# A change to a kernel

A Trainium2 kernel in raw Bass for eight cores. Each change is traced through the code before it is run; then its result is given, and at the end why.

## The inputs

From the reference program:

~~~python
kernel_name = 'mk_vit_tower_cls_d4_tok_img1024_r4_60f518'
~~~

The reference program's inputs, by name, type and shape, before any split over the cores:

~~~text
x: float32 [4, 5, 128, 128]
cls_tok: float32 [1, 1, 256]
L0_tok_W: float32 [320, 256]
L0_tok_gamma: float32 [256]
L0_attn_WQ: float32 [1024, 256]
L0_attn_bQ: float32 [1024]
L0_attn_WK: float32 [1024, 256]
L0_attn_bK: float32 [1024]
L0_attn_WV: float32 [1024, 256]
L0_attn_bV: float32 [1024]
L0_attn_WO: float32 [256, 1024]
L0_attn_bO: float32 [256]
L0_attn_Wg: float32 [1024, 256]
L0_attn_bg: float32 [1024]
L0_attn_alpha_logit: float32 [16, 64]
L0_attn_ln_gamma: float32 [256]
L0_attn_ln_beta: float32 [256]
L0_ffn_w1_shared: float32 [256, 1024]
L0_ffn_w2_shared: float32 [1024, 256]
L0_ffn_w1_routed: float32 [8, 256, 1024]
L0_ffn_w2_routed: float32 [8, 1024, 256]
L0_ffn_w_router: float32 [256, 8]
L1_attn_W_qkv: float32 [3072, 256]
L1_attn_b_qkv: float32 [3072]
L1_attn_W_o: float32 [256, 1024]
L1_attn_b_o: float32 [256]
L1_ffn_Wg: float32 [16, 256]
L1_ffn_W1: float32 [16, 256, 256]
L1_ffn_b1: float32 [16, 256]
L1_ffn_W2: float32 [16, 256, 256]
L1_ffn_b2: float32 [16, 256]
L1_ffn_W3: float32 [16, 256, 256]
L1_ffn_b3: float32 [16, 256]
L2_attn_Wq: float32 [256, 256]
L2_attn_Wk: float32 [256, 256]
L2_attn_Wv: float32 [256, 256]
L2_ffn_classifier_weight: float32 [40, 256]
L2_ffn_e_score_correction_bias: float32 [40]
L2_ffn_gate_up_proj: float32 [40, 256, 256]
L2_ffn_down_proj: float32 [32, 256, 128]
L3_attn_W_in: float32 [256, 1024]
L3_attn_W_delta: float32 [512, 512]
L3_attn_b_delta: float32 [512]
L3_attn_W_B: float32 [512, 16]
L3_attn_W_C: float32 [512, 16]
L3_attn_A_log: float32 [512, 16]
L3_attn_D_param: float32 [512]
L3_attn_W_out: float32 [512, 256]
L3_ffn_gate_w: float32 [8, 256]
L3_ffn_gate_b: float32 [8]
L3_ffn_w1: float32 [8, 1024, 256]
L3_ffn_b1: float32 [8, 1024]
L3_ffn_w2: float32 [8, 256, 1024]
L3_ffn_b2: float32 [8, 256]
~~~

## The kernel

This version passes the check below. Parts that the changes do not touch are left out, as marked.

~~~python
from contextlib import ExitStack
import numpy as np
import concourse.bass as bass
from concourse import mybir
P = 128
D = 256
C = D // P
CORES = 8
B = 4
N = 257
T = N + 1
OWN = 130
PRE = N - OWN
# ... lines 14 to 28 left out
DI, NS, KT = 512, 16, 4
class Ffn:
    def __init__(self, name, units, mt, gated, experts, rows, top, width, ahead, lag, lead, up_load, dn_load, loads_first):
# ... lines 32 to 39 left out
        self.bank_slots = 4 if width <= OWN else 2
# ... lines 41 to 46 left out
FFNS = [Ffn("f0", 9, 8, False, 8, 9, 2, T, 1, 0, 0, 1, 1, 9), Ffn("f1", 16, 2, True, 16, 16, 4, T, 3, 7, 4, 2, 4, 10),
        Ffn("f2", 32, 1, True, 40, 33, 6, T, 5, 13, 7, 4, 8, 10), Ffn("f3", 8, 8, False, 8, 8, 1, OWN, 1, 0, 0, 1, 1, 8)]
def columns(*parts):
    at, table = 0, {}
    for n, w in parts:
        table[n] = (at, at + w)
        at += w
    return table, at
CONSTS, CONST_W = columns(("ident", P), ("headones", P), ("causal", SCW),
                          ("hide_key", 2 * P), ("hide_query", 2 * P), ("unpad", 2 * 64), ("block16", QUADS * 16), ("k_one", 1), ("first", C * OWN), ("carry", 1), ("late", 1))
# ... lines 57 to 63 left out
LOADS += [("a3_in", 0, 2048), ("a3_delta", 0, 2048), ("a3_bcout", 0, 128 + 1024)] + FFNS[3].loads()
# ... lines 65 to 71 left out
def build(nc, dram, out):
# ... lines 73 to 79 left out
    with ctx:
# ... lines 81 to 83 left out
        def sem(name):
            if name not in sems:
                assert len(sems) < 157, sorted(sems)
                sems[name] = ctx.enter_context(nc.semaphore(name))
            return sems[name]
        HT = sb("HT", [P, C, T])
        HO = sb("HO", [P, C, OWN])
# ... lines 91 to 107 left out
        class Arena:
            def __init__(self, at):
                self.at = at
            def take(self, name, *shape, dtype=f32, rows=P):
                t = nc.alloc_sbuf_tensor_at(name, [P] + list(shape), dtype, offset=region + 4 * self.at)
                self.at += (int(np.prod(shape)) + 7) // 8 * 8
                assert region + 4 * self.at <= nc.sbuf_usable_end, (name, self.at)
                return t[tuple([slice(0, rows)] + [slice(None)] * len(shape))]
        ps = ctx.enter_context(nc.psum_tensor("ps", [P, 8, BANK], f32))
# ... lines 117 to 133 left out
        def parts(w):
            return [slice(0, w // 2), slice(w // 2, w)] if w > OWN else [slice(0, w)]
        def keep_clock(pe, n, x=mean_mat, bank=7):
            for _ in range(n):
                pe.matmul(ps[:, bank, 0:P], x, x, start=True, stop=True)
        class Norm:
# ... lines 140 to 150 left out
            def pe(self, pe):
# ... lines 152 to 156 left out
                keep_clock(pe, 2)
# ... lines 158 to 162 left out
                keep_clock(pe, 6)
            def act(self, act, between=None):
# ... lines 165 to 170 left out
                for i, c in self.parts:
                    act.wait_ge(sem("ln_var"), self.n + i)
                    act.activation(SQ[:, 0, c], ps[:, 2 + i, 0:c.stop - c.start], ACT.Ln, bias=epsc[:, self.eps:self.eps + 1], scale=self.scale).then_inc(sem("ln_log"), 1)
# ... lines 174 to 195 left out
        def ready_table(act, func):
            act.activation(epsc[:, 4:5], epsc[:, 0:1], func)
        low = Arena(0)
        xs = [low.take(f"xs{x}", C, T, dtype=fr) for x in ("hi", "lo")]
        weights_at = low.at
# ... lines 201 to 226 left out
        def tok_pe(pe):
            pe.wait_ge(sem("tok_zero"), 1)
            keep_clock(pe, 19)
# ... lines 230 to 259 left out
        attn = ar.at
# ... lines 261 to 275 left out
        def a0_pe(pe):
            n0.pe(pe)
            pe.wait_ge(sem("const_in"), 16)
            keep_clock(pe, 3)
# ... lines 280 to 334 left out
            def mix(n):
                pe.wait_ge(sem("pair_vsb"), n + 1)
                if n == HP - 1:
                    keep_clock(pe, 10)
# ... lines 339 to 346 left out
            def output(n):
                if n == HP - 1:
                    keep_clock(pe, 4)
                pe.wait_ge(sem("pair_og"), n + 1)
                for d in range(C):
                    mm = pe.matmul(ps[:, 3 + 3 * d, 0:N], raw("a0", n)[:, 1024 + d * P:1024 + (d + 1) * P], og0, start=True, stop=True)
                mm.then_inc(sem("pair_y"), 1)
            project(0)
            keep_clock(pe, 5, bank=6)
            scores(0)
            project(1)
            for n in range(HP):
# ... lines 359 to 361 left out
                output(n)
                if n + 2 < HP:
                    project(n + 2)
        def decay_act(act):
            act.wait_ge(sem("ln_eps"), 4)
            ready_table(act, ACT.Ln)
# ... lines 368 to 370 left out
            act.activation(lga[:, 2, :], lga[:, 1, :], ACT.Ln, bias=1.0).then_inc(sem("a0_lga"), 1)
# ... lines 372 to 388 left out
        def a0_act(act):
# ... lines 390 to 398 left out
            for i, c in n0.parts:
                act.activation(rs0[:, 0, c], ps[:, 2 + i, 0:c.stop - c.start], ACT.Ln, bias=epsc[:, 0:1]).then_inc(sem("a0_log"), 1)
# ... lines 401 to 409 left out
            for n in range(HP):
# ... lines 411 to 415 left out
                act.activation(g0[n % 2], ps[:, 2, 0:N], ACT.Silu, bias=w[:, 1283:1284]).then_inc(sem("a0_vg"), 1)
# ... lines 417 to 420 left out
            ready_table(act, ACT.Ln)
        def a0_dve(dve):
# ... lines 423 to 473 left out
            def gate(n):
                g = g0[n % 2]
                dve.wait_ge(sem("a0_last"), n + 1)
                dve.tensor_tensor(lastv, vl0[:, n % 2:n % 2 + 1], ps[:, 3, 0:1], ALU.mult).then_inc(sem("a0_lastv"), 1)
                dve.wait_ge(sem("pair_o"), n + 1)
                dve.wait_ge(sem("a0_vg"), n + 1)
                dve.tensor_tensor(og0[:, 0:N - 1], ps[:, 6, 0:N - 1], g[:, 0:N - 1], ALU.mult)
                dve.wait_ge(sem("a0_lastv"), n + 1)
                dve.scalar_tensor_tensor(og0[:, N - 1:N], ps[:, 6, N - 1:N], lastv, g[:, N - 1:N], ALU.add, ALU.mult).then_inc(sem("pair_og"), 1)
# ... lines 483 to 494 left out
            for n in range(HP):
                gate(n)
# ... lines 497 to 521 left out
        class Layer:
# ... lines 523 to 540 left out
            def sem(self, n):
                return sem(f"ff_{n}")
            def total(self, n):
                f, p = self.f, self.p
                every, plain, split = f.units * f.groups, not f.gated, f.split
                return {"xs": len(parts(f.width)) * split, "wuhi": every * split, "wu": every * split, "wdhi": f.units * f.dn_parts * split, "wd": f.units * f.dn_parts * split,
                        "hps": every, "sig": every, "raw": every * f.gated, "raws": f.units * f.gated,
                        "hi": (f.units if f.gated else every) * split, "hid": (f.units if f.gated else every) * split, "out": f.units, "taken": f.units * plain,
                        "added": f.units if plain else 1, "logits": 1, "cw": 1, "cwps": 1, "cwt": 1, "rows_out": 16,
                        **{f"rows{i}": 16 * (i < len(self.chunks)) for i in range(4)},
                        "shifted": p in ("f0", "f2"), "prob": p != "f3", "zero": 2 * (p == "f2")}[n]
            def at(self, n, v):
                return self.sem(n), sum(x.total(n) for x in Layer.all[:self.index]) + v
            def wait(self, eng, n, v):
                if v > 0:
                    eng.wait_ge(*self.at(n, v))
            def done(self):
                return self.at("added", self.total("added"))
# ... lines 559 to 747 left out
        class Gated(Layer):
            def place(self, ar):
# ... lines 750 to 757 left out
                assert al.at <= floor
# ... lines 759 to 771 left out
            def pe(self, pe):
# ... lines 773 to 775 left out
                for s in self.steps_range():
                    o = s - f.lag - 2
                    for g in range(f.groups):
# ... lines 779 to 785 left out
                        if g == 0 and 0 <= o < f.units:
                            if s > f.units:
                                self.wait(pe, "raw", f.units * f.groups)
                                keep_clock(pe, 1 if s < f.units + f.lag - f.lead + 2 else 0, bank=0)
                            self.output(pe, o)
                keep_clock(pe, 4, bank=0)
            def output(self, pe, o):
                f, w = self.f, self.f.width
                self.wait(pe, "wd", o + 1)
                self.wait(pe, "hid", o + 1)
                if o == 0:
                    self.wait(pe, "cwt", 1)
                if self.p == "f1" and o == 0:
                    for d in range(C):
                        pe.matmul(ps[:, 4 + d, 0:w], vec("f1_b2")[0:16, d * P:(d + 1) * P], self.cwt, start=True, stop=False)
                fresh, final = o == 0 and self.p != "f1", o == f.units - 1
                for d in range(C):
                    for m in range(f.mt):
                        mm = split3(pe, ps[:, 4 + d, 0:w], [x[:, m * D + d * P:m * D + (d + 1) * P] for x in self.wd[o % len(self.wd)]],
                                    [x[:, m, :] for x in self.hid[o % 3]], fresh and m == 0, final and m == f.mt - 1)
                mm.then_inc(self.sem("out"), 1)
            def act(self, act):
# ... lines 808 to 810 left out
                for s in self.steps_range():
                    v, r = s - f.lag + f.lead, s - f.lag
                    if s == f.units:
                        ready_table(act, ACT.Ln)
                    for g in range(f.groups):
                        if s < f.units:
# ... lines 817 to 820 left out
                            act.activation(self.sig[G % 2], self.bank(G, 0), ACT.Silu, bias=bias).then_inc(self.sem("sig"), 1)
# ... lines 822 to 879 left out
        class Plain(Layer):
# ... lines 881 to 906 left out
            def pe(self, pe):
# ... lines 908 to 949 left out
                if f.split:
                    keep_clock(pe, 11, bank=0)
            def act(self, act):
# ... lines 953 to 956 left out
                for u in range(f.units):
                    for g in range(f.groups):
                        G = u * f.groups + g
                        self.wait(act, "hps", G + 1)
                        if f.split:
                            self.wait(act, "hid", G - 2)
                            act.activation(self.raw[G % 3], self.bank_pair(G), ACT.Silu).then_inc(self.sem("sig"), 1)
# ... lines 964 to 974 left out
                if f.split:
                    ready_table(act, ACT.Ln)
# ... lines 977 to 1055 left out
        def a1_pe(pe):
# ... lines 1057 to 1086 left out
            def mix(n):
                pe.wait_ge(sem("pair_added"), HP + 1 + n + 1)
                if n == HP - 1:
                    keep_clock(pe, 7)
# ... lines 1091 to 1096 left out
            def output(n):
                if n == HP - 1:
                    keep_clock(pe, 4)
                pe.wait_ge(sem("pair_og"), HP + n + 1)
                for d in range(C):
                    mm = pe.matmul(ps[:, 3 + 3 * d, 0:N], raw("a1", n)[:, 768 + d * P:768 + (d + 1) * P], og1, start=True, stop=True)
                mm.then_inc(sem("pair_y"), 1)
# ... lines 1104 to 1107 left out
            for n in range(HP):
# ... lines 1109 to 1111 left out
                output(n)
# ... lines 1113 to 1232 left out
        def a2_pe(pe):
# ... lines 1234 to 1264 left out
            def score(n, bank):
# ... lines 1266 to 1275 left out
                if n >= 2:
                    keep_clock(pe, 2, bank=bank)
# ... lines 1278 to 1344 left out
            keep_clock(pe, 4, bank=2)
            final(1)
            keep_clock(pe, 10, bank=2)
        def a2_act(act):
# ... lines 1349 to 1381 left out
            take(QUADS - 1)
            b = FINAL2[1]
            act.wait_ge(sem("a2_f"), 2)
            act.activation(rc2[1], ps[:, b + 1, 0:N], ACT.Ln).then_inc(sem("a2_ln"), 1)
            act.wait_ge(sem("a2_ln"), 1)
            act.activation(rc2[1], rc2[1], ACT.Exp, scale=-1.0).then_inc(sem("a2_inv"), 1)
        def a2_dve(dve):
            n2.dve(dve)
            def taken_values():
                dve.wait_ge(sem("a2_vps"), 1)
                dve.wait_ge(sem("a2_zero"), 4)
                for t in range(2):
                    dve.tensor_copy(vt2[:, t, :, 0:ONE], ps[:, 0, t * D:(t + 1) * D].rearrange("p (h x) -> p h x", x=16))
                own_head = ident[0:HEADS, 0:HEADS]
                dve.tensor_copy(vr2[:, :, ONE], own_head)
                dve.tensor_tensor(vr2[:, :, 0:ONE], ps[0:HEADS, 1, 0:D].rearrange("p (h x) -> p h x", x=16), spread(own_head, 16), ALU.mult).then_inc(sem("a2_vsb"), 1)
            def last_token(j):
                dve.wait_ge(sem("a2_qk"), j + 1)
                heads = const("block16")[:, j * HEADS:(j + 1) * HEADS]
                dve.tensor_scalar(qlx2[:, j], spread(heads[:, H4 * j:H4 * (j + 1)], 32), q2[j][:, N - 1:N], None, ALU.mult)
                dve.tensor_scalar(kl2[:, j], heads, k2[j][:, N - 1:N], None, ALU.mult).then_inc(sem("a2_ql"), 1)
            def maxima(n, bank):
                if n == LAST:
                    dve.wait_ge(sem("a2_sl"), 1)
                    dve.tensor_reduce(ml2, ps[:, bank:bank + QUADS, 0:N], AX.X, ALU.max, negate=True).then_inc(sem("a2_ml"), 1)
                    return
                dve.wait_ge(sem("a2_s"), n + 1)
                dve.tensor_reduce(nmx2[:, n // 2, n % 2, :, ONE], ps[:, bank:bank + H4, 0:N], AX.X, ALU.max, negate=True).then_inc(sem("a2_m"), 1)
            def lowered(j):
                dve.wait_ge(sem("a2_ql"), j + 1)
                dve.wait_ge(sem("a2_ml"), 1)
                dve.scalar_tensor_tensor(q2[j][:, N - 1:N], const("k_one"), ml2[:, j:j + 1], q2[j][:, N - 1:N], ALU.mult, ALU.add)
                dve.wait_ge(sem("a2_t"), j + 1)
                dve.tensor_tensor(q2[j][:, 0:N - 1], q2[j][:, 0:N - 1], ps[:, 4 + j, 0:N - 1], ALU.add).then_inc(sem("a2_qm"), 1)
            def add(c):
                b = FINAL2[c]
                dve.wait_ge(sem("a2_f"), c + 1)
                if c == 0:
                    dve.reciprocal(rc2[0], ps[:, b + 1, 0:N]).then_inc(sem("a2_rc"), 1)
                dve.wait_ge(sem(("a2_rc", "a2_inv")[c]), 1)
                dve.tensor_tensor(zo2[c], ps[:, b, 0:N], rc2[c], ALU.mult).then_inc(sem("a2_zo"), 1)
                dve.wait_ge(sem("a2_zo"), c + 1)
                dve.tensor_tensor(HT[:, c, 0:N], HT[:, c, 0:N], zo2[c], ALU.add).then_inc(sem("a2_taken"), 1)
            taken_values()
            last_token(0)
            for n, (which, bank) in enumerate(PHASE1):
                maxima(which, bank)
                if n < 3:
                    last_token(n + 1)
            for j in range(QUADS):
                lowered(j)
            for k in range(f2.f.ahead):
                f2.low_up(dve, k, 0)
            add(0)
            add(1)
        def a2_pool(pool):
            pool.wait_ge(*f1.done())
            pool.memset(vt2[:, :, :, ONE:32], 0.0).then_inc(sem("a2_zero"), 1)
            pool.wait_ge(sem("a2_zero"), 1)
            pool.memset(vt2[:, :, :, ONE], 1.0).then_inc(sem("a2_zero"), 1)
            pool.memset(vr2, 0.0).then_inc(sem("a2_zero"), 1)
            pool.memset(nmx2, 0.0).then_inc(sem("a2_zero"), 1)
        h_a2 = (sem("a2_taken"), 2)
        f2 = Gated(FFNS[2], HT, h_a2)
        XP = XN2
        n3 = Norm(HT, XP, f2.done())
        ar = Arena(a3_floor)
        SCAN = N - 1
        PAIRS = NS // 2
        STEPS = KT * PAIRS
        u3, r3, d3 = ar.take("u3", KT, N), ar.take("r3", KT, OWN), ar.take("d3", KT, N)
        ab3, du3 = ar.take("ab3", KT, N), ar.take("du3", KT, N)
        y3 = [ar.take(f"y3{i}", OWN) for i in range(KT)]
        a3c, a3e = ar.take("a3c", KT * NS), ar.take("a3e", KT * NS)
        b03, h03, bt3 = ar.take("b03", NS), ar.take("h03", KT, NS), ar.take("bt3", 2, NS)
        dg3 = ar.take("dg3", 2, NS, P)
        dt3 = [ar.take(f"dt3{i}", 2, P) for i in range(2)]
        ct3 = ar.take("ct3", OWN)
        c3 = ar.take("c3", NS, OWN)
        dA3 = [ar.take(f"dA3{i}", 2, SCAN) for i in range(6)]
# ... lines 1462 to 1468 stand in the diff
        win3 = raw("a3_in").rearrange("p (k m) -> p k m", m=2 * DI)
        wde3 = raw("a3_delta").rearrange("p (k m) -> p k m", m=DI)
# ... lines 1471 to 1487 stand in the diff
            pe.wait_ge(*n3.done())
            loaded(pe, "a3_in")
            for m in range(KT):
# ... lines 1491 to 1497 stand in the diff
            def delta(m):
                if m:
                    pe.wait_ge(sem("a3_dt"), m)
                for k in range(KT):
                    if m == 0:
                        pe.wait_ge(sem("a3_u"), k + 1)
                    mm = pe.matmul(delta_out, wde3[:, k, m * P:(m + 1) * P], u3[:, k, :], start=(k == 0), stop=(k == KT - 1))
                mm.then_inc(sem("a3_deps"), 1)
# ... lines 1506 to 1517 stand in the diff
            def spread_c(j):
                pe.wait_ge(sem("a3_ct"), 1)
                if j >= 2:
                    pe.wait_ge(sem("a3_cact"), j - 1)
                for i in range(2):
                    n = 2 * j + i
                    mm = pe.matmul(c_out(j)[:, i * OWN:(i + 1) * OWN], ident[:, n:n + 1].broadcast_to([P, P]), ct3, start=True, stop=True)
                mm.then_inc(sem("a3_cps"), 1)
            def turn_du(ct):
                pe.wait_ge(sem("a3_du"), ct + 1)
                for t in range(2):
                    mm = pe.transpose(dt_out[:, t * P:(t + 1) * P], du3[:, ct, 1 + t * P:1 + (t + 1) * P], ident)
                mm.then_inc(sem("a3_dtps"), 1)
            def inputs(q):
                ct, j = q // PAIRS, q % PAIRS
                if j == 0:
                    pe.wait_ge(sem("a3_dt"), ct + 1)
                if ct == 0:
                    if j < DG_LOW:
# ... lines 1537 to 1544 stand in the diff
                    mm = pe.matmul(state_in(q)[:, :, t * P:(t + 1) * P], dt3[ct % 2][:, t, :], dg3[:, t, 2 * j:2 * j + 2, :], start=True, stop=True)
                mm.then_inc(sem("a3_dbu"), 1)
# ... lines 1547 to 1554 stand in the diff
                pe.wait_ge(*((sem("a3_hl"), 1) if final else (sem("a3_hc"), q + 1)))
                rows = 1 if j % 2 and not final else 2
                for i in range(rows):
# ... lines 1558 to 1564 stand in the diff
            loaded(pe, "a3_delta")
# ... lines 1566 to 1573 stand in the diff
            inputs(3)
            for j in range(C_AHEAD):
                spread_c(j)
            delta(1)
            for q in range(STEPS + SUM_LAG - 1):
                if q % PAIRS == (4 if q < PAIRS else 3) and q < STEPS - PAIRS:
                    turn_du(q // PAIRS + 1)
                if q + BC_AHEAD < STEPS:
                    inputs(q + BC_AHEAD)
                if q < PAIRS - C_AHEAD:
# ... lines 1584 to 1596 stand in the diff
            for d in range(C):
                output(KT - 1, d)
        def a3_act(act):
            n3.act(act)
            act.wait_ge(sem("ln_log"), n3.n + 1)
            act.activation(rs3, SQ[:, 0, 0:OWN], ACT.Exp, scale=-0.5).then_inc(sem("a3_rs"), 1)
            act.activation(a3e, vec("A_log"), ACT.Exp).then_inc(sem("a3_ae"), 1)
# ... lines 1604 to 1612 stand in the diff
                act.wait_ge(sem("a3_deps"), m + 1)
                act.activation(e, delta_out, ACT.Abs, bias=b).then_inc(sem("a3_abs"), 1)
                if m:
                    act.activation(d3[:, m, :], delta_out, ACT.Relu, bias=b).then_inc(sem("a3_pre"), 1)
                act.wait_ge(sem("a3_abs"), m + 1)
                act.activation(e, e, ACT.Exp, scale=-1.0).then_inc(sem("a3_sp"), 1)
                act.wait_ge(sem("a3_sp"), 2 * m + 1)
                act.activation(e, e, ACT.Ln, bias=1.0).then_inc(sem("a3_sp"), 1)
            def decays(q):
                ct, j = q // PAIRS, q % PAIRS
                act.wait_ge(sem("a3_delta"), ct + 1)
                if q >= DA:
                    act.wait_ge(sem("a3_scan"), q - DA + 1)
                for i in range(2):
                    col = ct * NS + 2 * j + i
                    e = act.activation(dA3[q % DA][:, i, :], d3[:, ct, 1:N], ACT.Exp, scale=a3c[:, col:col + 1])
                e.then_inc(sem("a3_da"), 1)
            def take_turned(ct):
                act.wait_ge(sem("a3_dtps"), ct + 1)
                if ct >= 2:
                    act.wait_ge(sem("a3_dbu"), PAIRS * (ct - 1))
                act.copy(dt3[ct % 2], dt_out.rearrange("p (t d) -> p t d", d=P)).then_inc(sem("a3_dt"), 1)
            def take_c(j):
                act.wait_ge(sem("a3_cps"), j + 1)
                act.copy(c3[:, 2 * j:2 * j + 2, :], c_out(j).rearrange("p (n t) -> p n t", t=OWN)).then_inc(sem("a3_cact"), 1)
            softplus(0)
            act.wait_ge(sem("a3_a"), 1)
            C_WITH = {3: [0], 4: [1], 5: [2, 3], 6: [4, 5], 7: [6, 7]}
            for q in range(STEPS):
                ct, j = q // PAIRS, q % PAIRS
                decays(q)
                if q == 0:
                    take_turned(0)
                for c in C_WITH.get(q, []):
                    take_c(c)
                if ct + 1 < KT and j == (4 if ct == 0 else 1):
# ... lines 1649 to 1654 stand in the diff
            dve.wait_ge(sem("ln_sq"), n3.n + 1)
            dve.tensor_copy(XN[:, :, 0:OWN], XC[:, :, 0:OWN]).then_inc(sem("a3_xp"), 1)
            dve.wait_ge(sem("a3_xp"), 1)
            dve.copy_predicated(XC[:, :, own], first, XN[:, :, 0:OWN]).then_inc(sem("a3_xp"), 1)
            dve.wait_ge(sem("ln_rstd"), n3.n)
            dve.wait_ge(sem("a3_xp"), 2)
            dve.tensor_tensor(XP[:, :, 0:PRE], XC[:, :, 0:PRE], over(SQ[:, 1, 0:PRE], C), ALU.mult).then_inc(sem("ln_out"), 1)
            dve.wait_ge(sem("ln_rstd"), n3.n + 1)
            dve.wait_ge(sem("a3_rs"), 1)
            dve.wait_ge(sem("ln_out"), n3.n)
            dve.copy_predicated(SQ[:, 1, own], first[:, 0, :], rs3).then_inc(sem("a3_xp"), 1)
            dve.wait_ge(sem("a3_xp"), 3)
            dve.tensor_tensor(XP[:, :, own], XC[:, :, own], over(SQ[:, 1, own], C), ALU.mult).then_inc(sem("ln_out"), 1)
            dve.tensor_copy(HO[:, :, :], HT[:, :, own]).then_inc(sem("a3_ho"), 1)
            dve.wait_ge(sem("a3_ho"), 1)
            dve.copy_predicated(HO[:, :, :], first, HT[:, :, 0:OWN]).then_inc(sem("a3_ho"), 1)
            for ct in range(KT):
                dve.tensor_scalar(dD3[:, ct, :], ident, vec("D_param")[:, ct:ct + 1], None, ALU.mult).then_inc(sem("a3_dD"), 1)
            dve.wait_ge(sem("a3_ae"), 1)
            dve.tensor_scalar(a3c, a3e, -1.0, None, ALU.mult).then_inc(sem("a3_a"), 1)
            dve.memset(ct3, 0.0).then_inc(sem("a3_ctz"), 1)
            def softplus(m):
                dve.wait_ge(sem("a3_pre"), m + 1)
                dve.wait_ge(sem("a3_sp"), 2 * m + 2)
                dve.tensor_tensor(d3[:, m, :], d3[:, m, :], ab3[:, m, :], ALU.add).then_inc(sem("a3_delta"), 1)
            def first_values(m):
                dve.wait_ge(sem("a3_b0"), 1)
                dve.wait_ge(sem("a3_du"), m + 1)
                dve.tensor_scalar(h03[:, m, :], b03, du3[:, m, 0:1], None, ALU.mult).then_inc(sem("a3_h0"), 1)
            def diagonals(j):
                n = slice(2 * j, 2 * j + 2)
                dve.scalar_tensor_tensor(dg3[:, 0, n, :], over(ident, 2), const("late"), spread(bt_out[0][:, n], P), ALU.mult, ALU.mult).then_inc(sem("a3_dg_low"), 1)
                dve.tensor_tensor(dg3[:, 1, n, :], over(ident, 2), spread(bt_out[1][:, n], P), ALU.mult).then_inc(sem("a3_dg_low"), 1)
            def scan(q):
                ct, j = q // PAIRS, q % PAIRS
                dve.wait_ge(sem("a3_da"), q + 1)
                dve.wait_ge(sem("a3_dbu"), q + 1)
                if j == 0:
                    dve.wait_ge(sem("a3_h0"), ct + 1)
                if q >= HB:
                    dve.wait_ge(sem("a3_tot"), q - HB + 1)
                for i in range(2):
                    n = 2 * j + i
                    ins = dve.tensor_tensor_scan(hb3[q % HB][:, i, :], dA3[q % DA][:, i, :], state_in(q)[:, i, :], h03[:, ct, n:n + 1], ALU.mult, ALU.add)
                ins.then_inc(sem("a3_scan"), 1)
            def finish(ct):
                dve.wait_ge(sem("a3_tot"), PAIRS * (ct + 1))
                dve.wait_ge(sem("a3_r"), KT)
# ... lines 1703 to 1718 stand in the diff
                if q == 1:
                    dve.wait_ge(sem("a3_ctps"), 1)
                    dve.wait_ge(sem("a3_ctz"), 1)
                    dve.tensor_copy(ct3[0:NS, :], ct_out).then_inc(sem("a3_ct"), 1)
                if ct + 1 < KT:
                    if j == (4 if ct == 0 else 2):
                        softplus(ct + 1)
                    if q == 4:
                        dve.wait_ge(sem("a3_delta"), 2)
# ... lines 1728 to 1735 stand in the diff
            dve.tensor_tensor(h[:, :, kept], h[:, :, kept], c3[:, 2 * PAIRS - 2:2 * PAIRS, :], ALU.mult).then_inc(sem("a3_hl"), 1)
            finish(KT - 1)
            dve.wait_ge(sem("a3_ho"), 2)
            for d in range(C):
                dve.wait_ge(sem("a3_o"), d + 1)
                ins = dve.tensor_tensor(HO[:, d, :], HO[:, d, :], z_out(d), ALU.add)
            ins.then_inc(sem("a3_added"), 1)
        def a3_pool(pool):
            def diagonals(j):
                n = slice(2 * j, 2 * j + 2)
                for t in range(2):
                    pool.tensor_tensor(dg3[:, t, n, :], over(ident, 2), spread(bt3[:, t, n], P), ALU.mult).then_inc(sem("a3_dg_high"), 1)
            pool.wait_ge(sem("a3_bt"), 2)
            for j in range(DG_LOW, DG_LOW + 3):
                diagonals(j)
            for q in range(STEPS - 1):
                ct, j = q // PAIRS, q % PAIRS
                pool.wait_ge(sem("a3_scan"), q + 1)
                if q < PAIRS:
                    pool.wait_ge(sem("a3_cact"), q + 1)
                h = hb3[q % HB]
                if j % 2:
                    pool.tensor_tensor(h[:, :, kept], h[:, :, kept], c3[:, 2 * j:2 * j + 2, :], ALU.mult).then_inc(sem("a3_hm"), 1)
                    pool.wait_ge(sem("a3_hm"), q // 2 + 1)
                    pool.tensor_tensor(h[:, 0, kept], h[:, 0, kept], h[:, 1, kept], ALU.add).then_inc(sem("a3_hc"), 1)
                else:
                    pool.tensor_tensor(h[:, :, kept], h[:, :, kept], c3[:, 2 * j:2 * j + 2, :], ALU.mult).then_inc(sem("a3_hc"), 1)
                if 0 < ct < KT - 1 and j == 2:
                    pool.wait_ge(sem("a3_delta"), ct + 2)
                    pool.tensor_tensor(du3[:, ct + 1, :], d3[:, ct + 1, :], u3[:, ct + 1, :], ALU.mult).then_inc(sem("a3_du"), 1)
                if q < PAIRS - DG_LOW - 3:
                    diagonals(DG_LOW + 3 + q)
        h_a3 = (sem("a3_added"), 1)
        f3 = Plain(FFNS[3], HO, h_a3)
        def freed(k):
            what, u, _ = LOADS[k]
            return {"a0": (sem("pair_y"), u + 1), "a1": (sem("pair_y"), HP + u + 1), "a2": (sem("a2_proj"), 2 * QUADS), "a2v": (sem("a2_vps"), 1),
                    "f0_up": f0.at("wu", 4 * (u + 1)), "f0_dn": f0.at("wd", 4 * (u + 1)),
                    "f1_up": f1.at("wu", 2 * 2 * (u + 1)), "f1_dn": f1.at("wd", 4 * (u + 1)),
                    "f2_up": f2.at("wu", 4 * (u + 1)), "f2_dn": f2.at("wd", 8 * (u + 1)),
                    "a3_in": (sem("a3_rps"), KT), "a3_delta": (sem("a3_deps"), KT), "a3_bcout": (sem("a3_o"), C),
                    "f3_up": f3.at("hps", 4 * (u + 1)), "f3_dn": f3.at("out", u + 1)}[what]
        def source(k):
            what, u, _ = LOADS[k]
            return dram["w_" + what][u]
        block = ctx.enter_context(nc.Block())
        @block.sync
        def _(sp):
            tok_load(sp)
            rows_at = {PLACE[f"{x.p}_up", 0] + x.f.loads_first: x for x in (f0, f1, f2, f3)}
            for k, (_, _, words) in enumerate(LOADS):
                if k == 2:
                    const_load(sp)
                if k in rows_at:
                    rows_at[k].rows(sp)
                if k >= RING:
                    sp.wait_ge(*freed(k - RING))
                sp.dma_start(ring[:, k % RING, 0:words], source(k)).then_inc(sem(f"ring{k % RING}"), 16)
            sp.wait_ge(*f3.done())
            sp.dma_start(out.rearrange("(c p) t -> p c t", p=P), HO[:, :, :]).then_inc(sem("stored"), 16)
            sp.wait_ge(sem("stored"), 16)
        @block.tensor
        def _(pe):
            tok_pe(pe)
            tok_norm.pe(pe)
            a0_pe(pe)
            f0.pe(pe)
            a1_pe(pe)
            f1.pe(pe)
            a2_pe(pe)
            f2.pe(pe)
            a3_pe(pe)
            f3.pe(pe)
        @block.scalar
        def _(act):
            decay_act(act)
            tok_norm.act(act, lambda: first_powers(act))
            a0_act(act)
            f0.act(act)
            a1_act(act)
# ... lines 1816 to 1926 left out
def kernel(**inputs):
# ... lines 1928 to 1931 left out
    for core in range(CORES):
# ... lines 1933 to 1935 left out
    out = nc.dram_tensor("out_0", (D, OWN), mybir.dt.float32, kind="ExternalOutput").ap()
# ... lines 1937 to 1939 left out
    return np.stack([np.concatenate([halves[2 * b], halves[2 * b + 1][2 * OWN - N:]]) for b in range(B)])
~~~

## The check

Each version is built for the chip and then run in the instruction-level simulator with its race detector on. The run must end, and the outputs must be finite and agree with the reference within bounds. A version can fail by a data race, a semaphore race, a deadlock, NaN or inf, wrong values, a read of memory that it has not written, or a refusal by the build. The simulator fills memory that was never written with NaN and refuses most reads of bytes that still belong to an earlier tile.

## Change 1, to the kernel above

~~~diff
--- before.py
+++ after.py
@@ -1462,7 +1462,7 @@
         hb3 = [ar.take(f"hb3{i}", 2, SCAN) for i in range(8)]
         dD3, rs3 = ar.take("dD3", KT, P), ar.take("rs3", OWN)
         DA, HB = len(dA3), len(hb3)
-        BC_AHEAD, C_AHEAD, DG_LOW, SUM_LAG = 4, 2, 2, 3
+        BC_AHEAD, C_AHEAD, DG_LOW, SUM_LAG = 4, 2, 1, 3
         state_bank = [4, 5, 6, 7]
         wbc3 = raw("a3_bcout")[:, 0:KT * 2 * NS].rearrange("p (k n) -> p k n", n=2 * NS)
         wo3 = raw("a3_bcout")[:, KT * 2 * NS:KT * 2 * NS + KT * D].rearrange("p (k d) -> p k d", d=D)
@@ -1471,17 +1471,18 @@
         own = slice(PRE, N)
         kept = slice(PRE - 1, SCAN)
         def res_out(m):
-            return ps[:, 4 + m, 0:OWN]
+            return ps[:, 0, m * OWN:(m + 1) * OWN] if m < 3 else ps[:, 2, OWN:2 * OWN]
         def c_out(j):
             return ps[:, 3 - j % 2, 0:2 * OWN]
         def y_out(ct):
-            return ps[:, 1 + ct % 2, 0:OWN]
+            bank, at = ((1, 0), (2, 0), (1, OWN), (3, 0))[ct]
+            return ps[:, bank, at:at + OWN]
         def z_out(d):
-            return ps[:, 3 - 2 * d, 0:OWN]
+            return ps[:, 1 + d, 2 * OWN:3 * OWN]
         def state_in(q):
             return ps[:, state_bank[q % BC_AHEAD], :].rearrange("p (n t) -> p n t", t=SCAN)
         bt_out = [ps[:, 1, t * NS:(t + 1) * NS] for t in range(2)]
-        b0_out, ct_out = ps[:, 1, 2 * NS:3 * NS], ps[0:NS, 2, 0:OWN]
+        b0_out, ct_out = ps[:, 2, 0:NS], ps[0:NS, 2, 0:OWN]
         delta_out, dt_out = ps[:, 0, 0:N], ps[:, 0, 0:2 * P]
         def a3_pe(pe):
             n3.pe(pe)
@@ -1491,7 +1492,8 @@
                 for k in range(C):
                     mm = pe.matmul(ps[:, m, 0:N], win3[:, k, m * P:(m + 1) * P], XP[:, k, 0:N], start=(k == 0), stop=(k == C - 1))
                 mm.then_inc(sem("a3_ups"), 1)
-            for m in range(KT):
+            def gate(m):
+                pe.wait_ge(sem("a3_dt"), KT)
                 for k in range(C):
                     mm = pe.matmul(res_out(m), win3[:, k, DI + m * P:DI + (m + 1) * P], XP[:, k, own], start=(k == 0), stop=(k == C - 1))
                 mm.then_inc(sem("a3_rps"), 1)
@@ -1506,12 +1508,14 @@
             def columns_of_b():
                 for t in range(2):
                     for k in range(KT):
-                        pe.matmul(bt_out[t], u3[:, k, 1 + t * P:1 + (t + 1) * P], wbc3[:, k, 0:NS], start=(k == 0), stop=(k == KT - 1))
-                keep_clock(pe, 2, bank=3)
+                        mm = pe.matmul(bt_out[t], u3[:, k, 1 + t * P:1 + (t + 1) * P], wbc3[:, k, 0:NS], start=(k == 0), stop=(k == KT - 1))
+                mm.then_inc(sem("a3_btps"), 1)
+                keep_clock(pe, 1, bank=3)
                 for k in range(KT):
                     mm = pe.matmul(b0_out, u3[:, k, 0:1].broadcast_to([P, P]), wbc3[:, k, 0:NS], start=(k == 0), stop=(k == KT - 1))
                 mm.then_inc(sem("a3_btps"), 1)
             def rows_of_c():
+                pe.wait_ge(sem("a3_b0"), 1)
                 for k in range(KT):
                     mm = pe.matmul(ct_out, wbc3[:, k, NS:2 * NS], u3[:, k, own], start=(k == 0), stop=(k == KT - 1))
                 mm.then_inc(sem("a3_ctps"), 1)
@@ -1537,8 +1541,6 @@
                         pe.wait_ge(sem("a3_dg_low"), 2 * (j + 1))
                     else:
                         pe.wait_ge(sem("a3_dg_high"), 2 * (j - DG_LOW + 1))
-                if q == 0:
-                    pe.wait_ge(sem("a3_r"), KT)
                 if q >= BC_AHEAD:
                     pe.wait_ge(sem("a3_scan"), q - BC_AHEAD + 1)
                 for t in range(2):
@@ -1547,8 +1549,6 @@
             def total(q):
                 ct, j = q // PAIRS, q % PAIRS
                 if j == 0:
-                    if ct >= 2:
-                        pe.wait_ge(sem("a3_y"), ct - 1)
                     pe.wait_ge(sem("a3_dD"), KT)
                     pe.matmul(y_out(ct), dD3[:, ct, :], u3[:, ct, own], start=True, stop=False)
                 final = q == STEPS - 1
@@ -1558,7 +1558,7 @@
                     mm = pe.matmul(y_out(ct), ident, hb3[q % HB][:, i, kept], start=False, stop=(j == PAIRS - 1 and i == rows - 1))
                 mm.then_inc(sem("a3_tot"), 1)
             def output(ct, d):
-                pe.wait_ge(sem("a3_y"), ct + 1)
+                pe.wait_ge(sem("a3_y"), max(ct + 1, KT - 1))
                 mm = pe.matmul(z_out(d), wo3[:, ct, d * P:(d + 1) * P], y3[ct], start=(ct == 0), stop=(ct == KT - 1))
                 if ct == KT - 1:
                     mm.then_inc(sem("a3_o"), 1)
@@ -1566,8 +1566,9 @@
             delta(0)
             loaded(pe, "a3_bcout")
             columns_of_b()
+            keep_clock(pe, 3, bank=3)
             turn_du(0)
-            keep_clock(pe, 3, bank=3)
+            keep_clock(pe, 1, bank=3)
             for q in range(3):
                 inputs(q)
             rows_of_c()
@@ -1584,13 +1585,15 @@
                     spread_c(q + C_AHEAD)
                 if q in (PAIRS - 3, 2 * PAIRS - 3):
                     delta(q // PAIRS + 2)
+                if STEPS - PAIRS <= q < STEPS - PAIRS + 2:
+                    for m in range(2):
+                        gate(2 * (q - STEPS + PAIRS) + m)
+                if q >= SUM_LAG:
+                    total(q - SUM_LAG)
                 if q == STEPS:
                     for ct in range(KT - 1):
-                        output(ct, 1)
-                if q >= SUM_LAG:
-                    total(q - SUM_LAG)
-                if q % PAIRS == 5 and PAIRS < q < STEPS:
-                    output(q // PAIRS - 1, 0)
+                        for d in range(C):
+                            output(ct, d)
             keep_clock(pe, 3, bank=4)
             total(STEPS - 1)
             keep_clock(pe, 3, bank=4)
@@ -1604,9 +1607,6 @@
             for m in range(KT):
                 act.wait_ge(sem("a3_ups"), m + 1)
                 act.activation(u3[:, m, :], ps[:, m, 0:N], ACT.Silu).then_inc(sem("a3_u"), 1)
-            for m in range(KT):
-                act.wait_ge(sem("a3_rps"), m + 1)
-                act.activation(r3[:, m, :], res_out(m), ACT.Silu).then_inc(sem("a3_r"), 1)
             ready_table(act, ACT.Exp)
             def softplus(m):
                 e, b = ab3[:, m, :], vec("b_delta")[:, m:m + 1]
@@ -1649,6 +1649,10 @@
                     softplus(ct + 1)
                 if ct + 1 < KT and j == (6 if ct == 0 else 7):
                     take_turned(ct + 1)
+            for m in range(KT):
+                act.wait_ge(sem("a3_rps"), KT)
+                act.activation(r3[:, m, :], res_out(m), ACT.Silu).then_inc(sem("a3_r"), 1)
+            ready_table(act, ACT.Ln)
         def a3_dve(dve):
             first = const("first").bitcast(u32).rearrange("p (c t) -> p c t", t=OWN)
             n3.centre(dve)
@@ -1703,16 +1707,16 @@
                 dve.tensor_tensor(y3[ct], y_out(ct), r3[:, ct, :], ALU.mult).then_inc(sem("a3_y"), 1)
             dve.wait_ge(sem("a3_abs"), 1)
             dve.tensor_scalar(d3[:, 0, :], delta_out, vec("b_delta")[:, 0:1], 0.0, ALU.add, ALU.max).then_inc(sem("a3_pre"), 1)
-            softplus(0)
-            dve.wait_ge(sem("a3_delta"), 1)
-            dve.tensor_tensor(du3[:, 0, :], d3[:, 0, :], u3[:, 0, :], ALU.mult).then_inc(sem("a3_du"), 1)
             dve.wait_ge(sem("a3_btps"), 1)
             dve.tensor_scalar(bt3[:, 0, :], bt_out[0], const("late"), None, ALU.mult).then_inc(sem("a3_bt"), 1)
             dve.tensor_copy(bt3[:, 1, :], bt_out[1]).then_inc(sem("a3_bt"), 1)
             diagonals(0)
+            softplus(0)
+            dve.wait_ge(sem("a3_delta"), 1)
+            dve.tensor_tensor(du3[:, 0, :], d3[:, 0, :], u3[:, 0, :], ALU.mult).then_inc(sem("a3_du"), 1)
+            dve.wait_ge(sem("a3_btps"), 2)
             dve.tensor_scalar(b03, b0_out, const("carry"), None, ALU.mult).then_inc(sem("a3_b0"), 1)
             first_values(0)
-            diagonals(1)
             for q in range(STEPS):
                 ct, j = q // PAIRS, q % PAIRS
                 scan(q)
@@ -1728,8 +1732,11 @@
                         dve.tensor_tensor(du3[:, 1, :], d3[:, 1, :], u3[:, 1, :], ALU.mult).then_inc(sem("a3_du"), 1)
                     if j == 6:
                         first_values(ct + 1)
-                if j == 5 and ct:
-                    finish(ct - 1)
+                if q == STEPS - 3:
+                    finish(0)
+                    finish(1)
+                if q == STEPS - 2:
+                    finish(2)
             h = hb3[(STEPS - 1) % HB]
             dve.wait_ge(sem("a3_scan"), STEPS)
             dve.wait_ge(sem("a3_cact"), PAIRS)
~~~

### Trace

1. Hunks in order.
 - DG_LOW goes 2 to 1: dg_low/dg_high counts.
 - PSUM maps: res_out moves to bank 0 (0:390) and bank 2 (130:260). y_out moves to bank 1 at 0, bank 2 at 0, bank 1 at 130, bank 3 at 0. z_out moves to banks 1 and 2 at 260:390, b0_out to bank 2.
 - The residual projection becomes `gate(m)`, which waits a3_dt.
 - columns_of_b gains a second a3_btps increment; rows_of_c waits a3_b0.
 - inputs loses its a3_r wait; total loses `a3_y, ct - 1`; output waits max(ct + 1, 3).
 - Clock matmuls around turn_du; the PE loop gains gates, and total now precedes the outputs at q=32.
 - ACT: the r3 Silus move behind the loop, and a table load is added.
 - DVE: bt work comes before softplus(0), with a wait for a3_btps 2; diagonals(1) is dropped; finish(0), finish(1) go to q=29 and finish(2) to q=30.

2. Do the diagonal counts agree? With DG_LOW=1, DVE does j=0 and raises dg_low to 2, which `2 * (j + 1)` asks. Pool does j=1,2,3 first, then j=4+q for q<4, so j=7 is last. inputs(1) waits dg_high 2, inputs(3) waits 6, inputs(7) waits 14; each is reached by Pool's two increments per j. The counts close.

3. Can the first steps stall? inputs(4), at PE q=0, waits dg_high 8, hence Pool's q=0, which needs scan 1 and cact 1. `take_c(0)` runs at ACT q=3 and needs cps 1; spread_c(0) and spread_c(1) precede the PE loop. inputs(7), at PE q=3, needs Pool q=3 and cact 4, hence cps 4 from spread_c(3) at PE q=1, whose own wait is cact 2. rows_of_c waits a3_b0, and DVE reaches that through btps 2, already issued on PE. No cycle there.

4. Are bt_out and b0_out safe by bank? DVE waits btps 1 and reads bank 1, while PE goes to bank 3 and then bank 2 for b0. DVE reads b0 after btps 2. PE returns to bank 2 only after `pe.wait_ge(sem("a3_b0"), 1)`. total(0) first enters bank 1 at PE q=3, behind waits on dg_low 2 and dg_high, which follow the DVE reads. This pair is ordered.

5. Do the gates overwrite live bank 0 data? They run at PE q=24 (m=0,1) and q=25 (m=2,3), behind a3_dt 4. take_turned(3) at ACT q=23 is the last bank 0 reader, after every delta. gate(3) opens bank 2 with start=True, which clears written-bits but not data; y_out(1) was complete at total(15), PE q=18. ACT waits rps 4 before any read. The ACT reads finish before a3_r 4, and every finish waits for that.

6. Do start flags break open sums? In bank 1, y2 starts at total(16), PE q=19, after total(7) ended y0 at q=10. The z groups start at q=32: bank 1 after total(23), bank 2 after gate(3). y3 is alone in bank 3 from PE q=27 to total(31). No group loses its bits; the values are right on this count.

7. Do late waits hang? DVE finish(0) at q=29 waits a3_r 4. ACT must pass decays(31), wanting scan 26, and rps 4 from PE q=25, where inputs(29) wants scan 26. Scans 0 to 29 are already issued on DVE. output waits a3_y 3, given by finish(2) at q=30, which wants tot 24 from PE q=26 with hc 24. No cycle.

8. Is y_out(0) read while PE writes its bank? Previously y_out(2) could begin only after `pe.wait_ge(sem("a3_y"), ct - 1)`, so the read of bank 1 had ended. That wait is gone, and both y0 (0:130) and y2 (130:260) now sit in bank 1. The reader is `dve.tensor_tensor(y3[ct], y_out(ct), ...)` in finish(0), after scan(29). The PE writers of bank 1 are total(16) to total(23), at PE q=19 to 26.

9. Which totals are finished before finish(0)? scan(29) waits a3_tot `q - HB + 1` = 29-8+1 = 22, covering total(0) to total(21). Its dbu 30 comes from inputs(29) at PE q=25, ahead of total(22) in program order. finish(0) itself asks a3_tot 8 and a3_r 4. a3_r 4 implies rps 4, whose last increment is gate(3), also ahead of total(22) at PE q=25. ACT's decays(31) adds only scan 26. Nothing there covers total(22) or total(23).

10. Does the reverse direction order them? total(22) waits hc 23 and total(23) waits hc 24, which are Pool events after scans 22 and 23; inputs(30) at PE q=26 waits scan 27. None follows finish(0), whose a3_y increment PE first waits on at q=32. So total(22) and total(23) write bank 1, all partitions, with no order either way against the DVE read of bank 1. The Trainium skill's PSUM page says a TensorE write and a VectorE read on one bank and quadrant collide even at disjoint columns. Different columns therefore do not close this.

11. Do the neighbours share it? finish(1) reads bank 2, whose last PE writes are gate(3), covered by a3_r, and the outputs, which wait a3_y 3. finish(2) waits tot 24, so bank 1 is quiet. finish(3) reads bank 3 after tot 32. The exposure is finish(0) alone.

12. Remaining points. y3 has one tile per ct, so delayed outputs keep their operands. `a3_in` is freed at rps 4, later but still reached. Whether XP shares bytes with a later tile lies in omitted lines; nothing printed shows an overlap. The added table load reads epsc, already in use.

13. Values, counts and progress hold up. The fault is the missing edge between finish(0) and total(22)/total(23) in bank 1. In a typical schedule those totals may end first, so a purely timing-based bank test could miss it; a detector based on ordering should report it. The forecast is a data race of the bank-conflict kind.

Verdict before the run: it fails with a data race (chance of passing: 29 in 100).

### Result

The version failed with a data race.

~~~text
PsumBankConflict: PSUM bank conflict (core 0): DVE READ(ps) and the earlier PE WRITE(ps) both use PSUM bank 1, partitions 0-31, and nothing orders them: the earlier instruction is PE instruction #3531 and engine DVE is only synchronized with PE instructions through #3526.
Prior Instruction I-4828 :  PE Matmult out=[dt.float32@ps_set+642:[[4096, 128], [1, 130]]] in=[dt.float32@hb37_267_set+126:[[512, 128], [1, 130]], dt.float32@consts_set:[[1609, 128], [1, 128]]] start_tensor_calc=False stop_tensor_calc=True tile_size=(128, 128) tile_position=(0, 0)  update:S[a3_tot]++1
Current Instruction I-8828 : DVE TensorTensor out=[dt.float32@y30_240_set:[[130, 128], [1, 130]]] in=[dt.float32@ps_set+512:[[4096, 128], [1, 130]], dt.float32@r3_236_set:[[520, 128], [1, 130]]] op=AluOpType.mult  update:S[a3_y]++1
~~~

## Trying a fix

Step 10 names it: `ps_set+642` is bank 1 column 130, written by total(23) (`hb37`, a3_tot), and `ps_set+512` is y0, read by finish(0) on DVE. The repair must make that read wait for a3_tot 24, before finish(0), keeping its place.

~~~diff
--- before.py
+++ after.py
@@ -1734,4 +1734,5 @@
                         first_values(ct + 1)
                 if q == STEPS - 3:
+                    dve.wait_ge(sem("a3_tot"), PAIRS * (KT - 1))
                     finish(0)
                     finish(1)
~~~

The wait covers every y2 write, and the next PE writes to bank 1 are the outputs, which wait for a3_y 3. The risk is a stall: PE reaches total(23) at q=26 after inputs(30), which needs scan 27, and hc 24 needs scan 24; both precede finish(0). No count changes. What remains is a second fault that the first one hid, likely in the later life of XP, whose placement is left out. Chance of passing: 85 in 100.

The patched version passed the check.

The pass confirms the order in the simulator's check (not run on a chip). It cures the fault. `finish(0)` no longer overlaps `total(22)` and `total(23)`, and `finish(1)`, which reads bank 2, is held too. "must make that read wait for a3_tot 24" is too strong: by the printed lines, a PE wait for `a3_y` 1 before `total(22)` would also order them. "What remains is a second fault" is not borne out; its XP part guessed at left-out lines.

## Why change 1 failed

The deciding rule, from the Trainium skill's PSUM page, is that TensorE and VectorE must not use one bank and quadrant at once, even at disjoint columns. Before the change y0 and y2 shared bank 1 as well, but the removed `pe.wait_ge(sem("a3_y"), ct - 1)` kept `total(16)` behind the read of y0. A chip could raise `PSUM_COLLISION` and return wrong data if the two overlap; how often they would is not measured.

The trace in hindsight. The forecast was right for the right cause. Step 9 decided it: `a3_tot` 22 and `a3_r` 4 leave `total(22)` and `total(23)` uncovered. Step 10 showed that no PE wait orders the opposite direction. Both hold on a recount.

The patched version shows no fault that the check reports in the diagonal counts, start flags, late gates or delayed outputs. Step 12 left open whether XP shares bytes with a later tile, which rests on left-out lines; the check reports no fault there either, in the simulator only. Step 13's remark about a timing-based test was not run.

To carry over. When a PSUM read is deferred and the wait that held back later matmuls is dropped, list every TensorE write to that bank in the quadrants of the read, at any column. Check that each is ordered against the read: either the reader waits for a count that covers the write, or TensorE waits for the end of the read before it issues the write.
